# A change to a kernel

A Trainium2 kernel in Tile for eight cores. Each change is traced through the code before it is run; then its result is given, and at the end why.

## The inputs

From the reference program:

~~~python
kernel_name = 'mk_recurrent_d1_jaxref_r8_442af5'
~~~

The reference program's inputs, by name, type and shape, before any split over the cores:

~~~text
L0_attn_x: bfloat16 [2, 1024, 512]
L0_attn_Wq: bfloat16 [512, 512]
L0_attn_Wkv: bfloat16 [512, 256]
L0_attn_Wo: bfloat16 [512, 512]
L0_attn_bo: bfloat16 [512]
L0_ffn_gate_w: bfloat16 [1376, 512]
L0_ffn_up_w: bfloat16 [1376, 512]
L0_ffn_down_w: bfloat16 [512, 1376]
L0_ffn_gate_a: bfloat16 [16, 512]
L0_ffn_gate_b: bfloat16 [1376, 16]
L0_ffn_up_a: bfloat16 [16, 512]
L0_ffn_up_b: bfloat16 [1376, 16]
L0_ffn_down_a: bfloat16 [16, 1376]
L0_ffn_down_b: bfloat16 [512, 16]
~~~

## The kernel

This version passes the check below. Lines that stand in the diff are not repeated here, as marked.

~~~python
import concourse.bass as bass
import concourse.tile as tile
from concourse import mybir
BF = mybir.dt.bfloat16
F16 = mybir.dt.float16
F32 = mybir.dt.float32
ALU = mybir.AluOpType
ACTF = mybir.ActivationFunctionType
PSUM = bass.MemoryType.PSUM
D = 512
HID = 1376
SH = HID // 8
# ... lines 13 to 19 stand in the diff
    return {}
def hw(t):
    return 128 if t < 10 else HID - 1280
def kernel(tc: tile.TileContext, ins: dict, outs: list) -> None:
    nc = tc.nc
    ins = {k: v[:] for k, v in ins.items()}
    x = ins["L0_attn_x"]
    out = outs[0][:]
    pid = nc.partition_id()
    c = pid % 4
    b = pid // 4
# ... lines 31 to 354 stand in the diff
                cc.wait_inc(recv, inc, acquire=[every[t][:]])
            for bb in range(2):
                nc.sync.dma_start(
# ... lines 358 to 381 stand in the diff
~~~

## The check

Each version is built for the chip and then run in the instruction-level simulator with its race detector on. The run must end, and the outputs must be finite and agree with the reference within bounds. A version can fail by a data race, a semaphore race, a deadlock, NaN or inf, wrong values, a read of memory that it has not written, or a refusal by the build. The simulator fills memory that was never written with NaN and refuses most reads of bytes that still belong to an earlier tile. Tile gives a tile its slot at its first write; tiles of one tag take their slots in the order in which the code first writes them, while other ready work may be reordered; a deadlock over slots is found when the kernel is built.

## Change 1, to the kernel above

~~~diff
--- before.py
+++ after.py
@@ -13,7 +13,7 @@
 RANK = 16
 NT = 11
 SBW = 2 * 4 * SH + NT * 64
-SHIFT = 280.0
+SHIFT = 320.0
 EPS = 1e-5
 GROUPS = [list(range(8))]
 def input_shard_spec():
@@ -31,324 +31,295 @@
     with (
         tc.tile_pool(name="const", bufs=1) as cp,
         tc.tile_pool(name="work", bufs=2) as wp,
-        tc.tile_pool(name="pp", bufs=4) as pp,
+        tc.tile_pool(name="pp", bufs=6) as pp,
         tc.tile_pool(name="ps_s", bufs=2, space=PSUM) as ps_s,
-        tc.tile_pool(name="ps_a", bufs=1, space=PSUM) as ps_a,
+        tc.tile_pool(name="ps_a", bufs=2, space=PSUM) as ps_a,
         tc.tile_pool(name="ps_m", bufs=2, space=PSUM) as ps_m,
+        tc.manual_schedule(),
     ):
+        ve, ac, gp, pe = nc.vector, nc.scalar, nc.gpsimd, nc.tensor
         xown = cp.tile([128, 2, 512], BF, name="xown")
         xv = x.rearrange("b (t i f) d -> b f i t d", t=2, i=128, f=4)
         nc.sync.dma_start(out=xown[:, 0, :], in_=xv[bass.ds(b, 1), bass.ds(c, 1), :, 0, :])
-        nc.scalar.dma_start(out=xown[:, 1, :], in_=xv[bass.ds(b, 1), bass.ds(c, 1), :, 1, :])
+        ac.dma_start(out=xown[:, 1, :], in_=xv[bass.ds(b, 1), bass.ds(c, 1), :, 1, :])
         wkv = cp.tile([128, 4, 256], BF, name="wkv")
         nc.sync.dma_start(out=wkv[:], in_=ins["L0_attn_Wkv"].rearrange("(k p) n -> p k n", p=128))
         wq = cp.tile([128, 4, 512], BF, name="wq")
-        nc.scalar.dma_start(out=wq[:], in_=ins["L0_attn_Wq"].rearrange("(k p) n -> p k n", p=128))
-        gw = {}
-        ga = {}
-        gb = {}
+        ac.dma_start(out=wq[:], in_=ins["L0_attn_Wq"].rearrange("(k p) n -> p k n", p=128))
+        gw, ga, gb = {}, {}, {}
         for n in ("gate", "up"):
             gw[n] = cp.tile([86, 2, 512], BF, name=f"{n}w")
-            nc.sync.dma_start(
-                out=gw[n][:],
-                in_=ins[f"L0_ffn_{n}_w"][bass.ds(pid * SH, SH), :].rearrange("(f p) d -> p f d", p=86),
-            )
             ga[n] = cp.tile([16, 512], BF, name=f"{n}a")
-            nc.gpsimd.dma_start(out=ga[n][:], in_=ins[f"L0_ffn_{n}_a"])
             gb[n] = cp.tile([86, 2, 16], BF, name=f"{n}b")
-            nc.gpsimd.dma_start(
-                out=gb[n][:],
-                in_=ins[f"L0_ffn_{n}_b"][bass.ds(pid * SH, SH), :].rearrange("(f p) d -> p f d", p=86),
-            )
         dw = cp.tile([64, HID], BF, name="dw")
+        da = cp.tile([16, HID], BF, name="da")
+        db = cp.tile([64, 16], BF, name="db")
+        wo = cp.tile([128, 8, 512], BF, name="wo")
+        def fsl(n):
+            return ins[n][bass.ds(pid * SH, SH), :].rearrange("(f p) d -> p f d", p=86)
+        for n in ("gate", "up"):
+            nc.sync.dma_start(out=gb[n][:], in_=fsl(f"L0_ffn_{n}_b"))
+            ac.dma_start(out=ga[n][:], in_=ins[f"L0_ffn_{n}_a"])
+        nc.sync.dma_start(out=db[:], in_=ins["L0_ffn_down_b"][bass.ds(pid * 64, 64), :])
+        for n in ("gate", "up"):
+            nc.sync.dma_start(out=gw[n][:], in_=fsl(f"L0_ffn_{n}_w"))
         nc.sync.dma_start(out=dw[:], in_=ins["L0_ffn_down_w"][bass.ds(pid * 64, 64), :])
-        da = cp.tile([16, HID], BF, name="da")
-        nc.gpsimd.dma_start(out=da[:], in_=ins["L0_ffn_down_a"])
-        db = cp.tile([64, 16], BF, name="db")
-        nc.gpsimd.dma_start(out=db[:], in_=ins["L0_ffn_down_b"][bass.ds(pid * 64, 64), :])
+        nc.sync.dma_start(out=da[:], in_=ins["L0_ffn_down_a"])
+        ones_f = cp.tile([128, 128], F32, name="ones_f")
+        ident_f = cp.tile([128, 128], F32, name="ident_f")
+        id16 = cp.tile([128, 128], F16, name="id16")
+        idb = cp.tile([128, 128], BF, name="idb")
+        epst = cp.tile([128, 1], F32, name="epst")
+        rowi = cp.tile([128, 1], F32, name="rowi")
+        mrow = cp.tile([128, 4, 32], F32, name="mrow")
+        ve.memset(ones_f[:], 1.0)
+        ve.memset(epst[:], EPS)
+        gp.affine_select(
+            out=ident_f[:], in_=ones_f[:], pattern=[[-1, 128]], compare_op=ALU.is_equal,
+            fill=0.0, base=0, channel_multiplier=1,
+        )
+        for g in range(4):
+            gp.iota(
+                rowi[32 * g : 32 * g + 32, :], pattern=[[0, 1]], base=0, channel_multiplier=1,
+                allow_small_or_imprecise_dtypes=True,
+            )
+        for g in range(4):
+            gp.iota(
+                mrow[32 * g : 32 * g + 32, :, :], pattern=[[1, 4], [4, 32]], base=-g, channel_multiplier=-4,
+                allow_small_or_imprecise_dtypes=True,
+            )
+        ve.memset(wo[:], 0.0)
         wkvv = wkv[:].rearrange("p k (h g a e) -> p k h g a e", h=2, g=4, a=2)
         wk2 = cp.tile([128, 4, 4, 2, 16], BF, name="wk2")
         wv2 = cp.tile([128, 4, 2, 4, 16], BF, name="wv2")
-        for h in range(2):
-            nc.vector.tensor_copy(wk2[:, :, :, h, :], wkvv[:, :, h, :, 0, :])
-            nc.gpsimd.tensor_copy(wv2[:, :, h, :, :], wkvv[:, :, h, :, 1, :])
         wq2 = cp.tile([128, 4, 2, 4, 4, 2, 16], BF, name="wq2")
         wqv = wq[:].rearrange("p k (g h r e) -> p k h r g e", g=4, h=2, r=4)
-        def place_wq(h, eng):
-            for rep in range(4):
-                for z in range(2):
-                    eng.tensor_copy(wq2[:, :, h, rep, :, z, :], wqv[:, :, h, rep])
-        wo = cp.tile([128, 8, 512], BF, name="wo")
-        nc.gpsimd.memset(wo[:], 0.0)
-        for g in range(4):
-            for h in range(2):
-                nc.gpsimd.dma_start(
-                    out=wo[32 * g : 32 * g + 16, 4 * h : 4 * h + 4, :],
-                    in_=ins["L0_attn_Wo"].rearrange("(g h r p) d -> h g p r d", h=2, g=4, r=4, p=16)[h, g],
-                )
-        nc.sync.dma_start(out=wo[16:17, 0, :], in_=ins["L0_attn_bo"].unsqueeze(0))
-        ones_f = cp.tile([128, 128], F32, name="ones_f")
-        nc.gpsimd.memset(ones_f[:], 1.0)
-        ident_f = cp.tile([128, 128], F32, name="ident_f")
-        nc.gpsimd.affine_select(
-            out=ident_f[:], in_=ones_f[:], pattern=[[-1, 128]], compare_op=ALU.is_equal,
-            fill=0.0, base=0, channel_multiplier=1,
-        )
-        id16 = cp.tile([128, 128], F16, name="id16")
-        nc.vector.tensor_copy(id16[:], ident_f[:])
-        idb = cp.tile([128, 128], BF, name="idb")
-        nc.vector.tensor_copy(idb[:], ident_f[:])
-        onesb = cp.tile([128, 32], BF, name="onesb")
-        nc.vector.memset(onesb[:], 1.0)
-        epst = cp.tile([128, 1], F32, name="epst")
-        nc.vector.memset(epst[:], EPS)
-        rowi = cp.tile([128, 32], F32, name="rowi")
-        for g in range(4):
-            nc.gpsimd.iota(
-                rowi[32 * g : 32 * g + 32, :], pattern=[[1, 32]], base=0, channel_multiplier=-1,
-                allow_small_or_imprecise_dtypes=True,
-            )
-        tab = cp.tile([128, 2, 5], F32, name="tab")
-        gp = nc.gpsimd
-        gp.tensor_scalar(tab[:, 0, 0:1], rowi[:, 15:16], 0.0, None, op0=ALU.is_ge)
-        gp.tensor_scalar(tab[:, 1, 0:1], rowi[:, 15:16], 0.0, None, op0=ALU.is_lt)
-        gp.tensor_scalar(tab[:, 0, 2:3], rowi[:, 16:17], 0.0, None, op0=ALU.is_equal)
-        gp.tensor_scalar(tab[:, 1, 2:3], rowi[:, 0:1], 0.0, None, op0=ALU.is_equal)
-        gp.tensor_scalar(tab[:, :, 1:2], tab[:, :, 0:1], -1.0, None, op0=ALU.mult)
-        gp.tensor_scalar(tab[:, :, 3:4], tab[:, :, 2:3], -1.0, 1.0, op0=ALU.mult, op1=ALU.add)
-        gp.tensor_scalar(tab[:, :, 4:5], tab[:, :, 2:3], -SHIFT, None, op0=ALU.mult)
-        sel = cp.tile([128, 5], F32, name="sel")
-        nc.vector.tensor_copy(sel[:].unsqueeze(1), tab[:, bass.ds(b, 1), :])
-        own, nown, e16, qm, qb = (sel[:, i : i + 1] for i in range(5))
-        m4 = cp.tile([128, 4, 32], BF, name="m4")
-        for r in range(4):
-            sl = slice(32 * r, 32 * r + 32)
-            if r > 0:
-                gp.tensor_scalar(
-                    m4[sl, 0:r, :], rowi[sl, :].unsqueeze(1).to_broadcast([32, r, 32]), 1.0, None, op0=ALU.is_ge
-                )
-            gp.tensor_scalar(
-                m4[sl, r:4, :], rowi[sl, :].unsqueeze(1).to_broadcast([32, 4 - r, 32]), 0.0, None, op0=ALU.is_ge
-            )
-        mask = cp.tile([128, 32], BF, name="mask")
-        nc.vector.tensor_copy(mask[:].unsqueeze(1), m4[:, bass.ds(c, 1), :])
-        selv = cp.tile([128, 64], F16, name="selv")
-        nc.vector.tensor_copy(selv[:], id16[:, bass.ds(b * 64, 64)])
+        wqz = wq2[:].rearrange("p k h r g z e -> p (k h r g z e)")
         vaug = cp.tile([128, 2, 8, 4, 32], F16, name="vaug")
         vz = vaug[:].rearrange("p b j g e -> p (b j g) e")
-        nc.gpsimd.memset(vz[:, :, 16:32], 0.0)
-        nc.gpsimd.memset(vz[:, :, 16:17], 1.0)
+        gp.memset(wqz[:, 0:2048], 0.0)
+        gp.memset(wqz[:, 2048:4096], 0.0)
+        tab = cp.tile([128, 2, 4], F32, name="tab")
+        sel = cp.tile([128, 4], F32, name="sel")
+        m4 = cp.tile([128, 4, 32], BF, name="m4")
+        mask = cp.tile([128, 32], BF, name="mask")
+        selv = cp.tile([128, 64], F16, name="selv")
+        esel = cp.tile([128, 4, 32], F32, name="esel")
+        own, nown, e16, qb = (sel[:, i : i + 1] for i in range(4))
         xnT = cp.tile([128, 4, 256], F16, name="xnT")
-        kT = [cp.tile([128, 8, 128], F16, name=f"kT{h}") for h in range(2)]
+        kT = [[cp.tile([128, 4, 128], F16, name=f"kT{h}{q}") for q in range(2)] for h in range(2)]
         qT = [[cp.tile([128, 4, 128], F16, name=f"qT{h}{t}") for t in range(2)] for h in range(2)]
         stats = cp.tile([128, 2, 6], F32, name="stats")
         mv = cp.tile([128, 2, 2], F32, name="mv")
         sd = cp.tile([128, 2], F32, name="sd")
         rs = cp.tile([128, 2], F32, name="rs")
+        kb = cp.tile([128, 2], F32, name="kb")
         kvs = cp.tile([128, 2, 8, 32], F16, name="kvs")
         kraw = cp.tile([128, 8, 8, 32], F16, name="kraw")
         vraw = cp.tile([128, 8, 8, 32], F16, name="vraw")
-        def ln(t):
-            nc.vector.bn_stats(stats[:, t, :], xown[:, t, :])
-            nc.vector.bn_aggr(mv[:, t, :], stats[:, t, :])
-            nc.scalar.activation(sd[:, t : t + 1], mv[:, t, 1:2], ACTF.Sqrt, bias=epst[:])
-            nc.vector.reciprocal(rs[:, t : t + 1], sd[:, t : t + 1])
+        def place_wq(h):
+            for rep in range(4):
+                ve.tensor_copy(wq2[:, :, h, rep, :, bass.ds(b, 1), :].squeeze(3), wqv[:, :, h, rep])
+        ve.tensor_copy(id16[:], ident_f[:])
+        ve.tensor_copy(selv[:], id16[:, bass.ds(b * 64, 64)])
+        for t in range(2):
+            ve.bn_stats(stats[:, t, :], xown[:, t, :])
+            ve.bn_aggr(mv[:, t, :], stats[:, t, :])
+            ac.activation(sd[:, t : t + 1], mv[:, t, 1:2], ACTF.Sqrt, bias=epst[:])
+        warm = cp.tile([128, 1], F32, name="warm")
+        ac.activation(warm[:], sd[:, 1:2], ACTF.Exp, scale=-1.0)
+        xns = []
+        for t in range(2):
+            ve.reciprocal(rs[:, t : t + 1], sd[:, t : t + 1])
             xn = wp.tile([128, 512], F16, name="xn")
-            nc.vector.tensor_scalar(
+            ve.tensor_scalar(
                 xn[:], xown[:, t, :], mv[:, t, 0:1], rs[:, t : t + 1], op0=ALU.subtract, op1=ALU.mult
             )
+            xns.append(xn)
+        for h in range(2):
+            ve.tensor_copy(wk2[:, :, :, h, :], wkvv[:, :, h, :, 0, :])
+        pts = []
+        for t in range(2):
             pt = ps_m.tile([128, 4, 128], F16, name="mt", tag="m")
             for k in range(4):
-                nc.tensor.transpose(pt[:, k, :], xn[:, k * 128 : k * 128 + 128], id16[:])
-            if t == 0:
-                nc.scalar.copy(xnT[:, :, 0:128], pt[:])
-            else:
-                nc.vector.tensor_copy(xnT[:, :, 128:256], pt[:])
-        def proj_kv():
-            pk = ps_m.tile([128, 2, 256], F32, name="mk", tag="m")
-            for a, w in enumerate((wk2, wv2)):
-                for k in range(4):
-                    nc.tensor.matmul(
-                        pk[:, a, :], w[:, k].rearrange("p a b e -> p (a b e)"), xnT[:, k, :],
-                        start=k == 0, stop=k == 3,
-                    )
-            kf = kvs[:].rearrange("p a j s -> p a (j s)")
-            nc.vector.tensor_copy(kf[:, 0, :], pk[:, 0, :])
-            nc.scalar.copy(kf[:, 1, :], pk[:, 1, :])
-            with tc.collective(replica_groups=GROUPS, shared_outs=[kraw[:], vraw[:]], sems=2) as cc:
-                for a, dst in enumerate((kraw, vraw)):
-                    inc = cc.remote_dma_broadcast_einops(
-                        dst[:], kvs[:, a], remote_sem=cc.sems[a], repeat="R p j s -> S p j R s"
-                    )
-                    cc.wait_inc(cc.sems[a], inc, acquire=[dst[:]])
-        def recv_kv():
-            kb = cp.tile([128, 2], F32, name="kb")
-            for h in range(2):
-                nc.vector.tensor_scalar(
-                    kb[:, h : h + 1], kraw[:, 0, 4 * h, 0:1], nown, e16, op0=ALU.mult, op1=ALU.add
-                )
-            for jh in range(2):
-                for h in range(2):
-                    js = slice(4 * jh, 4 * jh + 4)
-                    nc.vector.tensor_scalar(
-                        kT[h][:, js, :].rearrange("p j (c s) -> p j c s", c=4),
-                        kraw[:, js, 4 * h : 4 * h + 4, :], own, kb[:, h : h + 1], op0=ALU.mult, op1=ALU.add,
-                    )
-                    pv = ps_m.tile([128, 4, 64], F32, name="mvv", tag="m")
-                    for jj in range(4):
-                        nc.tensor.matmul(
-                            pv[:, jj, :], vraw[:, 4 * jh + jj, 4 * h : 4 * h + 4, :].rearrange("p c s -> p (c s)"),
-                            selv[:], start=True, stop=True,
-                        )
-                    nc.vector.tensor_copy(vaug[:, h, js, :, 0:16], pv[:].rearrange("p j (g e) -> p j g e", g=4))
-        def proj_q(h, t, on_act):
+                pe.transpose(pt[:, k, :], xns[t][:, k * 128 : k * 128 + 128], id16[:])
+            pts.append(pt)
+        ve.tensor_copy(xnT[:, :, 0:128], pts[0][:])
+        ac.copy(xnT[:, :, 128:256], pts[1][:])
+        for h in range(2):
+            ve.tensor_copy(wv2[:, :, h, :, :], wkvv[:, :, h, :, 1, :])
+        place_wq(0)
+        kf = kvs[:].rearrange("p a j s -> p a (j s)")
+        pk = []
+        for a, w in enumerate((wk2, wv2)):
+            p_ = ps_m.tile([128, 256], F32, name="mk", tag="m")
+            for k in range(4):
+                pe.matmul(
+                    p_[:], w[:, k].rearrange("p a b e -> p (a b e)"), xnT[:, k, :], start=k == 0, stop=k == 3,
+                )
+            pk.append(p_)
+        ve.tensor_copy(kf[:, 0, :], pk[0][:])
+        ac.copy(kf[:, 1, :], pk[1][:])
+        with tc.collective(replica_groups=GROUPS, shared_outs=[kraw[:], vraw[:]], sems=2) as cc:
+            for a, dst in enumerate((kraw, vraw)):
+                inc = cc.remote_dma_broadcast_einops(
+                    dst[:], kvs[:, a], remote_sem=cc.sems[a], repeat="R p j s -> S p j R s"
+                )
+                cc.wait_inc(cc.sems[a], inc, acquire=[dst[:]])
+        ve.tensor_scalar(tab[:, 0, 0:1], rowi[:], 16.0, None, op0=ALU.is_lt)
+        ve.tensor_scalar(tab[:, 1, 0:1], rowi[:], 16.0, None, op0=ALU.is_ge)
+        ve.tensor_scalar(tab[:, 0, 2:3], rowi[:], 16.0, None, op0=ALU.is_equal)
+        ve.tensor_scalar(tab[:, 1, 2:3], rowi[:], 0.0, None, op0=ALU.is_equal)
+        ve.tensor_scalar(tab[:, :, 1:2], tab[:, :, 0:1], -1.0, None, op0=ALU.mult)
+        ve.tensor_scalar(tab[:, :, 3:4], tab[:, :, 2:3], -SHIFT, None, op0=ALU.mult)
+        ve.tensor_copy(sel[:].unsqueeze(1), tab[:, bass.ds(b, 1), :])
+        def q_mm(h, t):
             pq = ps_m.tile([128, 4, 128], F32, name="mq", tag="m")
             for rep in range(4):
                 for k in range(4):
-                    nc.tensor.matmul(
+                    pe.matmul(
                         pq[:, rep, :], wq2[:, k, h, rep].rearrange("p g z e -> p (g z e)"),
                         xnT[:, k, 128 * t : 128 * t + 128], start=k == 0, stop=k == 3,
                     )
-            if on_act:
-                nc.scalar.activation(qT[h][t][:], pq[:], ACTF.Identity, bias=qb, scale=qm)
+                if rep == 1:
+                    yield
+            if t == 0:
+                ac.activation(qT[h][t][:], pq[:], ACTF.Identity, bias=qb)
             else:
-                nc.vector.tensor_scalar(qT[h][t][:], pq[:], qm, qb, op0=ALU.mult, op1=ALU.add)
-        ctxT = [cp.tile([128, 8, 128], BF, name=f"ctx{t}") for t in range(2)]
-        def attend(t, h):
-            O = ps_a.tile([128, 4, 128], F32, name="O")
-            L = ps_a.tile([128, 4, 128], F32, name="L")
-            nj = 4 * (t + 1)
-            for j in range(nj):
-                i0 = max(0, 32 * j - 128 * t)
-                n = 128 - i0
-                for pr in range(2):
-                    S = ps_s.tile([128, 2, 512], F32, name="S")
-                    P = pp.tile([128, 2, 512], BF, name="P")
-                    for gi in range(2):
-                        g = 2 * pr + gi
-                        nc.tensor.matmul(
-                            S[:, gi, 0 : 4 * n].rearrange("p (r n) -> p r n", r=4),
-                            kT[h][32 * g : 32 * g + 32, j, :],
-                            qT[h][t][32 * g : 32 * g + 32, :, i0:128],
-                            start=True, stop=True,
-                        )
-                    nc.scalar.activation(P[:, :, 0 : 4 * n], S[:, :, 0 : 4 * n], ACTF.Exp, scale=0.25)
-                    if 32 * j >= 128 * t:
-                        for gi in range(2):
-                            dv = P[:, gi, 0 : 4 * n].rearrange("p (r n) -> p r n", r=4)[:, :, 0:32]
-                            nc.gpsimd.tensor_tensor(
-                                dv, dv, mask[:].unsqueeze(1).to_broadcast([128, 4, 32]), op=ALU.mult
-                            )
-                    for gi in range(2):
-                        g = 2 * pr + gi
-                        rhs = P[:, gi, 0 : 4 * n].rearrange("p (r n) -> p r n", r=4)
-                        nc.tensor.matmul(
-                            O[32 * g : 32 * g + 32, :, i0:128], vaug[:, h, j, g, :], rhs,
-                            start=j == 0, stop=j == nj - 1, tile_position=(0, 32 * g),
-                        )
-                        nc.tensor.matmul(
-                            L[32 * g : 32 * g + 32, :, i0:128], onesb[:], rhs,
-                            start=j == 0, stop=j == nj - 1, tile_position=(0, 32 * g),
-                        )
-            R = wp.tile([128, 4, 128], F32, name="R")
-            nc.vector.reciprocal(R[:], L[:])
-            nc.vector.tensor_tensor(ctxT[t][:, 4 * h : 4 * h + 4, :], O[:], R[:], op=ALU.mult)
+                ve.tensor_scalar(qT[h][t][:], pq[:], qb, None, op0=ALU.add)
+            yield
+        def k_recv(h, q):
+            if q == 0:
+                ve.tensor_scalar(
+                    kb[:, h : h + 1], kraw[:, 0, 4 * h, 0:1], nown, e16, op0=ALU.mult, op1=ALU.add
+                )
+            ve.tensor_scalar(
+                kT[h][q][:].rearrange("p j (c s) -> p j c s", c=4),
+                kraw[:, 4 * q : 4 * q + 4, 4 * h : 4 * h + 4, :], own, kb[:, h : h + 1], op0=ALU.mult, op1=ALU.add,
+            )
+        def v_recv(h, q):
+            pv = ps_m.tile([128, 4, 64], F32, name="mvv", tag="m")
+            for jj in range(4):
+                pe.matmul(
+                    pv[:, jj, :], vraw[:, 4 * q + jj, 4 * h : 4 * h + 4, :].rearrange("p c s -> p (c s)"),
+                    selv[:], start=True, stop=True,
+                )
+            ve.tensor_copy(vaug[:, h, 4 * q : 4 * q + 4, :, 0:16], pv[:].rearrange("p j (g e) -> p j g e", g=4))
         send = cp.tile([128, SBW], BF, name="send")
         wgu = cp.tile([128, 8, 8, SH], BF, name="wgu")
         wdn = cp.tile([128, 8, NT, 64], BF, name="wdn")
         wguf = wgu[:].rearrange("p a r s -> p a (r s)")
-        def prep_weights():
-            nc.vector.memset(send[96:128, SBW - 64 : SBW], 0.0)
+        bT = cp.tile([16, 2 * SH + 64], BF, name="bT")
+        def prep_bt():
             pb = ps_m.tile([16, 2 * SH + 64], BF, name="mb", tag="m")
             for a, n in enumerate(("gate", "up")):
                 for f in range(2):
-                    nc.tensor.transpose(
+                    pe.transpose(
                         pb[:, a * SH + f * 86 : a * SH + f * 86 + 86], gb[n][:, f, :], idb[0:86, 0:86]
                     )
-            nc.tensor.transpose(pb[:, 2 * SH : 2 * SH + 64], db[:], idb[0:64, 0:64])
-            bT = cp.tile([16, 2 * SH + 64], BF, name="bT")
-            nc.vector.tensor_copy(bT[:], pb[:])
-            for a, n in enumerate(("gate", "up")):
-                for k2 in range(2):
-                    pw = ps_m.tile([128, 2, SH], F32, name="mw", tag="m")
-                    for kk in range(2):
-                        k = 2 * k2 + kk
-                        for f in range(2):
-                            o = pw[:, kk, f * 86 : f * 86 + 86]
-                            nc.tensor.matmul(o, gw[n][:, f, k * 128 : k * 128 + 128], idb[0:86, 0:86], start=True, stop=False)
-                            nc.tensor.matmul(
-                                o, ga[n][:, k * 128 : k * 128 + 128],
-                                bT[:, a * SH + f * 86 : a * SH + f * 86 + 86], start=False, stop=True,
-                            )
-                    o0 = a * 4 * SH + k2 * 2 * SH
-                    nc.vector.tensor_copy(send[:, o0 : o0 + 2 * SH], pw[:].rearrange("p k s -> p (k s)"))
-            for t0, t1 in ((0, 8), (8, 11)):
-                pd = ps_m.tile([128, 8, 64], F32, name="md", tag="m")
-                for t in range(t0, t1):
-                    m = hw(t)
-                    o = pd[0:m, t - t0, :]
-                    nc.tensor.matmul(o, dw[:, 128 * t : 128 * t + m], idb[0:64, 0:64], start=True, stop=False)
-                    nc.tensor.matmul(o, da[:, 128 * t : 128 * t + m], bT[:, 2 * SH :], start=False, stop=True)
-                o0 = 8 * SH + t0 * 64
-                nfull = min(t1, 10) - t0
-                nc.vector.tensor_scalar(
-                    send[:, o0 : o0 + 64 * nfull], pd[:, 0:nfull, :].rearrange("p t d -> p (t d)"), 0.5, None, op0=ALU.mult
-                )
-                if t1 == 11:
-                    nc.vector.tensor_scalar(
-                        send[0:96, SBW - 64 : SBW], pd[0:96, 2, :], 0.5, None, op0=ALU.mult
+            pe.transpose(pb[:, 2 * SH : 2 * SH + 64], db[:], idb[0:64, 0:64])
+            ve.tensor_copy(bT[:], pb[:])
+        def prep_gu(a, n, k2):
+            pw = ps_m.tile([128, 2, SH], F32, name="mw", tag="m")
+            for kk in range(2):
+                k = 2 * k2 + kk
+                for f in range(2):
+                    o = pw[:, kk, f * 86 : f * 86 + 86]
+                    pe.matmul(o, gw[n][:, f, k * 128 : k * 128 + 128], idb[0:86, 0:86], start=True, stop=False)
+                    pe.matmul(
+                        o, ga[n][:, k * 128 : k * 128 + 128],
+                        bT[:, a * SH + f * 86 : a * SH + f * 86 + 86], start=False, stop=True,
                     )
-        def gather_weights():
-            with tc.collective(replica_groups=GROUPS, shared_outs=[wgu[:], wdn[:]], sems=1) as cc:
+            o0 = a * 4 * SH + k2 * 2 * SH
+            ve.tensor_copy(send[:, o0 : o0 + 2 * SH], pw[:].rearrange("p k s -> p (k s)"))
+        def prep_dn(t0, t1):
+            pd = ps_m.tile([128, 8, 64], F32, name="md", tag="m")
+            for t in range(t0, t1):
+                m = hw(t)
+                o = pd[0:m, t - t0, :]
+                pe.matmul(o, dw[:, 128 * t : 128 * t + m], idb[0:64, 0:64], start=True, stop=False)
+                pe.matmul(o, da[:, 128 * t : 128 * t + m], bT[:, 2 * SH :], start=False, stop=True)
+            o0 = 8 * SH + t0 * 64
+            nfull = min(t1, 10) - t0
+            ve.tensor_scalar(
+                send[:, o0 : o0 + 64 * nfull], pd[:, 0:nfull, :].rearrange("p t d -> p (t d)"), 0.5, None, op0=ALU.mult
+            )
+            if t1 == 11:
+                ve.tensor_scalar(
+                    send[0:96, SBW - 64 : SBW], pd[0:96, 2, :], 0.5, None, op0=ALU.mult
+                )
+        def gather_w(which):
+            dst = (wgu, wdn)[which]
+            with tc.collective(replica_groups=GROUPS, shared_outs=[dst[:]], sems=1) as cc:
                 (recv,) = cc.sems
-                inc = cc.remote_dma_broadcast_einops(
-                    wgu[:], send[:, 0 : 8 * SH].rearrange("p (a s) -> p a s", a=8),
-                    remote_sem=recv, repeat="R p a s -> S p a R s",
-                )
-                inc += cc.remote_dma_broadcast_einops(
-                    wdn[:], send[:, 8 * SH :].rearrange("p (t d) -> p t d", d=64),
-                    remote_sem=recv, repeat="R p t d -> S p R t d",
-                )
-                cc.wait_inc(recv, inc, acquire=[wgu[:], wdn[:]])
+                if which == 0:
+                    inc = cc.remote_dma_broadcast_einops(
+                        wgu[:], send[:, 0 : 8 * SH].rearrange("p (a s) -> p a s", a=8),
+                        remote_sem=recv, repeat="R p a s -> S p a R s",
+                    )
+                else:
+                    inc = cc.remote_dma_broadcast_einops(
+                        wdn[:], send[:, 8 * SH :].rearrange("p (t d) -> p t d", d=64),
+                        remote_sem=recv, repeat="R p t d -> S p R t d",
+                    )
+                cc.wait_inc(recv, inc, acquire=[dst[:]])
         hid = cp.tile([128, NT + 1, 256], BF, name="hid")
         g2 = cp.tile([128, 2, 512], F32, name="g2")
+        ctxT = [cp.tile([128, 8, 128], BF, name=f"ctx{t}") for t in range(2)]
         def ffn_up():
+            prev = None
+            def post(t, pg):
+                m = hw(t)
+                th = wp.tile([128, 256], F32, name="th")
+                ac.activation(th[0:m], pg[0:m, 0, :], ACTF.Tanh, scale=0.5)
+                sl = wp.tile([128, 256], F32, name="sl")
+                ve.scalar_tensor_tensor(sl[0:m], th[0:m], 1.0, pg[0:m, 0, :], op0=ALU.add, op1=ALU.mult)
+                ve.tensor_tensor(hid[0:m, t, :], sl[0:m], pg[0:m, 1, :], op=ALU.mult)
             for t in range(NT):
                 m = hw(t)
                 pg = ps_m.tile([128, 2, 256], F32, name="mg", tag="m")
                 for a in range(2):
                     for k in range(4):
-                        nc.tensor.matmul(
+                        pe.matmul(
                             pg[0:m, a, :],
                             wguf[:, 4 * a + k, 128 * t : 128 * t + m], xnT[:, k, :], start=k == 0, stop=k == 3,
                         )
-                th = wp.tile([128, 256], F32, name="th")
-                nc.scalar.activation(th[0:m], pg[0:m, 0, :], ACTF.Tanh, scale=0.5)
-                sl = wp.tile([128, 256], F32, name="sl")
-                nc.vector.scalar_tensor_tensor(sl[0:m], th[0:m], 1.0, pg[0:m, 0, :], op0=ALU.add, op1=ALU.mult)
-                nc.vector.tensor_tensor(hid[0:m, t, :], sl[0:m], pg[0:m, 1, :], op=ALU.mult)
+                    if a == 0:
+                        if prev is not None:
+                            post(*prev)
+                        yield
+                prev = (t, pg)
+                yield
+            post(*prev)
+            yield
         def ffn_down(t):
             pf = ps_m.tile([128, 512], F32, name="mf", tag="m")
             for u in range(NT):
                 m = hw(u)
-                nc.tensor.matmul(
+                pe.matmul(
                     pf[:].rearrange("p (r d) -> p r d", r=8),
                     hid[0:m, u, t * 128 : t * 128 + 128],
                     wdn[0:m, :, u, :],
                     start=u == 0, stop=u == NT - 1,
                 )
+                if u % 3 == 2:
+                    yield
+            yield
             th = wp.tile([128, 512], F32, name="th2")
-            nc.scalar.activation(th[:], pf[:], ACTF.Tanh, scale=0.5)
-            nc.vector.scalar_tensor_tensor(g2[:, t, :], th[:], 1.0, pf[:], op0=ALU.add, op1=ALU.mult)
+            ac.activation(th[:], pf[:], ACTF.Tanh, scale=0.5)
+            ve.scalar_tensor_tensor(g2[:, t, :], th[:], 1.0, pf[:], op0=ALU.add, op1=ALU.mult)
+            yield
         every = [cp.tile([128, 8, 512], BF, name=f"every{t}") for t in range(2)]
         def finish(t):
             po = ps_m.tile([128, 512], F32, name="mo", tag="m")
             for u in range(8):
-                nc.tensor.matmul(po[:], ctxT[t][:, u, :], wo[:, u, :], start=u == 0, stop=u == 7)
+                pe.matmul(po[:], ctxT[t][:, u, :], wo[:, u, :], start=u == 0, stop=u == 7)
+                if u % 3 == 2:
+                    yield
             y = wp.tile([128, 512], F32, name="y")
-            nc.vector.scalar_tensor_tensor(y[:], po[:], 0.5, g2[:, t, :], op0=ALU.mult, op1=ALU.mult)
+            ve.scalar_tensor_tensor(y[:], po[:], 0.5, g2[:, t, :], op0=ALU.mult, op1=ALU.mult)
             yo = wp.tile([128, 512], BF, name="yo")
-            nc.vector.tensor_tensor(yo[:], y[:], xown[:, t, :], op=ALU.add)
+            ve.tensor_tensor(yo[:], y[:], xown[:, t, :], op=ALU.add)
             with tc.collective(replica_groups=GROUPS, shared_outs=[every[t][:]], sems=1) as cc:
                 (recv,) = cc.sems
                 inc = cc.remote_dma_broadcast_einops(every[t][:], yo[:], remote_sem=recv, repeat="R p f -> S p R f")
@@ -358,24 +329,128 @@
                     out=out[bb].rearrange("(t i c) d -> t i c d", t=2, i=128, c=4)[t],
                     in_=every[t][:, 4 * bb : 4 * bb + 4, :],
                 )
-        ln(0)
-        ln(1)
-        proj_kv()
-        place_wq(0, nc.vector)
-        proj_q(0, 0, True)
-        place_wq(1, nc.vector)
-        proj_q(1, 0, True)
-        prep_weights()
-        gather_weights()
-        proj_q(0, 1, True)
-        proj_q(1, 1, True)
-        recv_kv()
-        attend(0, 0)
-        attend(0, 1)
-        attend(1, 0)
-        ffn_up()
-        ffn_down(0)
-        finish(0)
-        ffn_down(1)
-        attend(1, 1)
-        finish(1)
+            yield
+        steps = [(t, h, j) for t in range(2) for h in range(2) for j in range(4 * (t + 1))]
+        Os = {}
+        def s_exp(s, pr):
+            t, h, j = s
+            i0 = max(0, 32 * j - 128 * t)
+            n = 128 - i0
+            S = ps_s.tile([128, 2, 512], F32, name="S")
+            P = pp.tile([128, 2, 512], BF, name="P")
+            for gi in range(2):
+                g = 2 * pr + gi
+                pe.matmul(
+                    S[:, gi, 0 : 4 * n].rearrange("p (r n) -> p r n", r=4),
+                    kT[h][j // 4][32 * g : 32 * g + 32, j % 4, :],
+                    qT[h][t][32 * g : 32 * g + 32, :, i0:128],
+                    start=True, stop=True,
+                )
+            ac.activation(P[:, :, 0 : 4 * n], S[:, :, 0 : 4 * n], ACTF.Exp, scale=0.25)
+            if 32 * j >= 128 * t:
+                dv = P[:, :, 0 : 4 * n].rearrange("p g (r n) -> p g r n", r=4)[:, :, :, 0:32]
+                ve.tensor_tensor(
+                    dv, dv, mask[:].unsqueeze(1).unsqueeze(1).to_broadcast([128, 2, 4, 32]), op=ALU.mult
+                )
+            return P
+        def pv(s, Ps):
+            t, h, j = s
+            i0 = max(0, 32 * j - 128 * t)
+            n = 128 - i0
+            nj = 4 * (t + 1)
+            if j == 0:
+                Os[t, h] = ps_a.tile([128, 4, 128], F32, name="O")
+            O = Os[t, h]
+            for g in range(4):
+                pe.matmul(
+                    O[32 * g : 32 * g + 32, :, i0:128], vaug[:, h, j, g, :],
+                    Ps[g // 2][:, g % 2, 0 : 4 * n].rearrange("p (r n) -> p r n", r=4),
+                    start=j == 0, stop=j == nj - 1, tile_position=(0, 32 * g),
+                )
+        def norm(t, h):
+            osb = wp.tile([128, 4, 128], F32, name="osb")
+            ve.tensor_copy(osb[:], Os[t, h][:])
+            lb = ps_m.tile([128, 4, 128], F32, name="lb", tag="m")
+            pe.matmul(lb[:], esel[:].rearrange("p g e -> p (g e)"), osb[:], start=True, stop=True)
+            R = wp.tile([128, 4, 128], F32, name="R")
+            ve.reciprocal(R[:], lb[:])
+            ve.tensor_tensor(ctxT[t][:, 4 * h : 4 * h + 4, :], osb[:], R[:], op=ALU.mult)
+        def fill0():
+            k_recv(1, 0)
+            prep_bt()
+            yield
+            prep_gu(0, "gate", 0)
+            yield
+            v_recv(0, 0)
+            prep_gu(0, "gate", 1)
+            yield
+            prep_gu(1, "up", 0)
+            yield
+            prep_gu(1, "up", 1)
+            gather_w(0)
+            yield
+            yield from q_mm(1, 0)
+            v_recv(1, 0)
+            yield
+            prep_dn(0, 8)
+            yield
+            prep_dn(8, 11)
+            gather_w(1)
+            yield
+            yield from q_mm(0, 1)
+            yield from q_mm(1, 1)
+            k_recv(0, 1)
+            v_recv(0, 1)
+            yield
+            k_recv(1, 1)
+            v_recv(1, 1)
+            yield
+        def fill1():
+            yield from ffn_up()
+            yield from ffn_down(0)
+            yield from finish(0)
+            yield from ffn_down(1)
+        def pull(f, n=1):
+            for _ in range(n):
+                if next(f, "end") == "end":
+                    return
+        ve.tensor_copy(idb[:], ident_f[:])
+        ve.memset(send[96:128, SBW - 64 : SBW], 0.0)
+        gp.memset(vz[:, :, 16:32], 0.0)
+        gp.memset(vz[:, :, 16:17], 1.0)
+        for g in range(4):
+            nc.sync.dma_start(
+                out=wo[32 * g : 32 * g + 16, :, :],
+                in_=ins["L0_attn_Wo"].rearrange("(g u p) d -> g p u d", g=4, u=8, p=16)[g],
+            )
+        nc.sync.dma_start(out=wo[16:17, 0, :], in_=ins["L0_attn_bo"].unsqueeze(0))
+        place_wq(1)
+        for _ in q_mm(0, 0):
+            pass
+        ve.tensor_scalar(m4[:], mrow[:], 0.0, None, op0=ALU.is_ge)
+        ve.tensor_copy(mask[:].unsqueeze(1), m4[:, bass.ds(c, 1), :])
+        ve.tensor_copy(
+            esel[:], ident_f[:].rearrange("p (g e) -> p g e", g=4)[:, :, 16:17].to_broadcast([128, 4, 32])
+        )
+        k_recv(0, 0)
+        f0, f1 = fill0(), fill1()
+        old = None
+        for i, s in enumerate(steps):
+            t = s[0]
+            p0 = s_exp(s, 0)
+            pull(f0, 2)
+            if t == 1 and i >= 12:
+                pull(f1, 2)
+            p1 = s_exp(s, 1)
+            if old is not None:
+                pv(*old)
+                if old[0][2] == 4 * old[0][0] + 3:
+                    norm(*old[0][:2])
+            if t == 1 and i >= 12:
+                pull(f1)
+            old = (s, (p0, p1))
+        pv(*old)
+        pull(f1, 100)
+        norm(1, 1)
+        for _ in finish(1):
+            pass
~~~

### Trace

1. The hunks, in order.
- `SHIFT` goes from 280 to 320.
- Pools: `pp` 4 to 6, `ps_a` 1 to 2 (the `L` tile goes away), and `tc.manual_schedule()` is entered.
- Loads move to the sync and scalar queues; `wo` is loaded by `u=8` instead of by `h, r`.
- Constants: `rowi` becomes [128,1]; `mrow`, `esel` and `warm` are new; `onesb` and `qm` go. `wq2` is zeroed and only plane `b` is filled.
- `kT` is split by `q`; the projections use separate `mk` tiles.
- The weight gather is split into `gather_w(0)` and `gather_w(1)`.
- `ffn_up`, `ffn_down`, `finish` and `q_mm` become generators.
- The attention loop is pipelined over `steps`, with row sums taken from `O` through `esel`.

2. PSUM space. `S` is [128,2,512] F32, 4 KiB or two banks, times 2 = 4 banks. `O` is 2 KiB times 2 = 2 banks. Tag `m` is at most 2 KiB times 2 = 2 banks. The total is 8 of 8. SBUF growth is 4 KiB for `P`, 4 KiB for `osb` and about 1 KiB of constants. The listed tiles come to roughly 170 KiB against the 208 KiB usable that the Trainium skill's SBUF page gives, so space closes.

3. Does `SHIFT = 320` underflow a row? With scale 0.25 the shift is 80. `kb = kraw0 * nown + e16` with `nown = -own` subtracts key 0 from every key, so key 0 scores exactly 0 and every causal row contains it. Each row sum is therefore at least exp(-80), about 1.8e-35, a normal bf16 and fp32 number. Its reciprocal is about 5.5e34, finite. The upper side gains room. F16 holds -320 exactly.

4. Is the row that carries the shift still clean without `qm`? For b=0, `e16` marks row 16 of each 32; that row lies in plane z=1, which `gp.memset(wqz...)` zeroes and `place_wq` leaves alone. So pq is 0 there and `bias=qb` gives -320. For b=1 the row is 0, in plane z=0, also zero. The two memsets cover 0:4096, and 4*2*4*4*2*16 = 4096. In `place_wq` the destination dims are p,k,g,z,e, so `squeeze(3)` removes z and matches p,k,g,e. The K row there is `kraw*0 + 1`.

5. Is the mask unchanged? `mrow[32g+p', c, s] = c + 4s - g - 4p'`. At c >= g, nonnegative means s >= p'; at c < g it means s >= p'+1. The removed block had `is_ge 0.0` for columns r:4 and `is_ge 1.0` for 0:r, the same. `rowi` is p', so `< 16` equals the old `15 - p' >= 0`.

6. Row sums. `vz[:, :, 16:17]` is 1, so O row 32g+16 is the sum of P. `esel[p,g,e]` is `ident_f[p, 32g+16]`, so the fp32 matmul puts that row into all 32 rows of group g. `O` is written in full at j=0 (i0=0) on all four quadrants, so `osb` holds no unwritten bytes. Rows 17 to 31 are zero and finite. Row 16 of `ctxT` becomes 1, which meets the bias row `wo[16:17, 0, :]`. The `wo` index u = 4h+r follows the source order g,h,r,p.

7. Does every read follow its write in code? `fill0` yields 16 times and is pulled twice per step. Before step 0's `s_exp`, `q_mm(0,0)`, `k_recv(0,0)`, `mask` and `esel` are traced. `pv` of step 0 runs at i=1, after that step's two pulls, of which the first runs `v_recv(0,0)` (up to yield 3). At i=4 `qT[1][0]` is needed: yield 7 is reached at i=3, as is `v_recv(1,0)` at yield 8. At i=8, t=1 begins: yields 11 to 14 give `qT[0][1]` and `qT[1][1]` by i=6, and yields 15 and 16 give the q=1 halves of `kT` and `vaug` at i=7. No read comes early.

8. `send`: the four `prep_gu` calls fill 0:8*SH before `gather_w(0)`. `prep_dn(0,8)` fills eight 64-column blocks, `prep_dn(8,11)` fills two more and rows 0:96 of the last; rows 96:128 were zeroed before the loop. `gather_w(1)` comes after. Each collective has its own semaphore and acquires its own `dst`, so the wait in one does not count increments of the other.

9. Slots of tag `m`, with two buffers. Can a held generator tile plus `lb` use both and block the next? `norm(0,0)` at i=4 follows yields 9 and 10, where no `m` tile is open. `norm(0,1)` at i=8 follows the end of `fill0`. `norm(1,0)` at i=16 follows 14 pulls of `f1`: `pg` of t=6 is open, its `post` still to come. `lb` takes the second slot, and its last reader, `ve.reciprocal(R[:], lb[:])`, is in the same `norm`. The next `pg` of t=7 then takes the slot that `lb` freed, since slots come from a free pool, and `post` of t=6 follows. `norm(1,1)` follows `pull(f1, 100)`. No three are open at once. In step 9's plain stretch, `pg` of t+1 and t fill two slots and `post(*prev)` frees one before the next first write.

10. `f1` yields 23 + 5 + 3 + 5 = 36 times, and twelve steps pull three each, so it is drained. `finish(0)` needs `ctxT[0]`, complete at i=8. `ffn_up` starts at i=12, after both gathers were traced.

11. P slots: old p0, p1 and new p0, p1 make 4 of 6. `O` has two slots, and `norm` copies one out before the next head's j=0 is issued.

12. PSUM neighbours: the two `gi` matmuls use different row tiles but write separate banks `S[:, 0]` and `S[:, 1]`, as the skill's PSUM page requires. The four `O` matmuls use column tiles of one row tile, each in its own quadrant, so `start` at j=0 clears only that quadrant's bits.

13. Operand legality: GpSimd work here (iota, affine_select, memsets) is all in SBUF. The mask multiply on VectorE has partition plus three free dims and both inputs in SBUF from partition 0. `lb` is the only PSUM input of its reciprocal. DMAs touch no PSUM, and casts happen on the engines.

14. Weighing: the riskiest new access is `lb` beside an open `pg`, closed by the reciprocal of `lb` that precedes the next `pg`. The ordering under `manual_schedule` is backward-looking everywhere traced. No fault was reached, so the forecast is that the version passes; the residue lies in builder behaviour that the lines do not show.

Verdict before the run: it passes the check (chance of passing: 82 in 100).

### Result

The version passed the check.

## Why change 1 passed

A near version read memory that it had not written, or went out of bounds:

~~~text
concourse.bass_interp.WorkerFailure: Worker process crashed during simulation: 1 (exit code 1), 2 (exit code 1), 3 (exit code 1), 4 (exit code 1), 5 (exit code 1), 6 (exit code 1), 7 (exit code 1), 8 (exit code 1)
Worker 1 raised RuntimeError: Attempt to read data for sbuf tensor vaug_169 (id: 29) accessed memory that's partially uninitialized
(The other workers' errors are in this exception's `raised`, and on stderr.)
~~~

From that version to this one:

~~~diff
--- before.py
+++ after.py
@@ -380,14 +380,17 @@
             prep_bt()
             yield
-            for a, n in enumerate(("gate", "up")):
-                for k2 in range(2):
-                    prep_gu(a, n, k2)
-                    yield
+            prep_gu(0, "gate", 0)
+            yield
+            v_recv(0, 0)
+            prep_gu(0, "gate", 1)
+            yield
+            prep_gu(1, "up", 0)
+            yield
+            prep_gu(1, "up", 1)
             gather_w(0)
-            v_recv(0, 0)
-            yield
+            yield
+            yield from q_mm(1, 0)
             v_recv(1, 0)
             yield
-            yield from q_mm(1, 0)
             prep_dn(0, 8)
             yield
~~~

In a software pipeline like this, `pv` must come after the fill that writes its `vaug` block. `pull(f0, 2)` resumes `fill0` twice per step, and `pv(*old)` for step 0 is traced at i=1. By then four yields are reached.

The passing order puts `v_recv(0, 0)` between yields 2 and 3, so the first pull of i=1 traces `ve.tensor_copy(vaug[:, h, 4 * q : 4 * q + 4, :, 0:16], ...)` before the read.

In the near version the four `prep_gu` calls take yields 2 to 5, and `v_recv(0, 0)` comes only on the way to yield 6, at i=2. `pv` then reads `vaug[:, 0, 0, g, :]` with columns 16:32 set by the memsets and 0:16 unwritten. That is the `partially uninitialized` read of `vaug_169` (the message names only the tensor; by the same count of pulls no other block is read before its write).

The same reorder also covers `qT[1][0]`. In the near version `q_mm(1, 0)` ended at yield 9, at i=4, after `s_exp(s, 0)` of i=4 read it. The message shown does not report that read. Now it ends at yield 7, at i=3.

The rule, from the code and the message: a read traced before its write gets no dependency on that write.

On a chip. No chip run of this version is shown, and a pass in the simulator leaves that open.

The trace in hindsight. The forecast was right. Step 7 decided it: it counted the yields against two pulls per step and placed `v_recv(0,0)` on the first pull of i=1, before `pv` of step 0, and `q_mm(1,0)` at yield 7 at i=3. Recounts agree: 16 yields in `fill0`, 36 in `f1`, 14 pulls before `norm(1,0)`, 8 PSUM banks. Step 14 named `lb` as the riskiest access, while the near run shows the `vaug` order to be the one that breaks. The pass settles the doubts over slots of tag `m` and over the builder under `tc.manual_schedule()` for this program; step 2's SBUF total was an estimate that the build accepts.

To carry over. Where a change interleaves producers as generator yields with a consumer loop, count the pulls made before each first read and check that the producing call lies before that yield, block by block.
